# A change to a kernel

A Trainium2 kernel in raw Bass for eight cores. Each change is traced through the code before it is run; then its result is given, and at the end why.

## The inputs

The reference program's inputs, by name, type and shape, before any split over the cores:

~~~text
L0_attn_hidden_states: float32 [8, 1024, 128]
L0_attn_norm_w: float32 [128]
L0_attn_norm_b: float32 [128]
L0_attn_in_proj_w: float32 [512, 128]
L0_attn_conv_w: float32 [256, 1, 4]
L0_attn_conv_b: float32 [256]
L0_attn_x_proj_w: float32 [96, 256]
L0_attn_dt_proj_w: float32 [256, 64]
L0_attn_dt_proj_b: float32 [256]
L0_attn_A_log: float32 [256, 16]
L0_attn_D: float32 [256]
L0_attn_out_proj_w: float32 [128, 256]
L0_ffn_mix_kernel: float32 [3, 128]
L0_ffn_W1: float32 [9, 128, 32]
L0_ffn_b1: float32 [9, 32]
L0_ffn_W2: float32 [9, 32, 128]
L0_ffn_b2: float32 [9, 128]
L0_ffn_Wo1: float32 [128, 32]
L0_ffn_bo1: float32 [32]
L0_ffn_Wo2: float32 [32, 9]
L0_ffn_bo2: float32 [9]
L0_ffn_gamma: float32 [128]
L0_ffn_beta: float32 [128]
~~~

## The kernel

This version passes the check below. Parts that the changes do not touch are left out, as marked.

~~~python
import numpy as np
import concourse.bass as bass
from concourse import mybir
from contextlib import ExitStack
f32 = mybir.dt.float32
bf16 = mybir.dt.bfloat16
ALU = mybir.AluOpType
ACT = mybir.ActivationFunctionType
AX = mybir.AxisListType
CORES, SEQ, DM = 8, 1024, 128
DI, DS, DC, DR = 256, 16, 4, 64
PATHS, PW = 9, 32
P = 128
TILES = SEQ // P
BLK = DI // P
DW = 32
NP = P // DW
J = P // DW
NG = DS // NP
EPS = 1e-5
CH = [152, 248, 248, 248, 128]
NC = len(CH)
TM = max(CH)
START = [sum(CH[:c]) for c in range(NC + 1)]
W = BLK * NG
UNITS = NC * W
DVE_N = (0, 1)
ST_RING = 3
YC_RING = 4
SUM_LAG = 2
AHEAD = 2
TR_TILES = [(0, 2), (2, 4), (4, 6), (6, 7), (7, 8)]
OUT_TILES = [(0, 1), (1, 3), (3, 5), (5, 7), (7, 8)]
FFN_TILES = [None, (0, 2), (2, 4), (4, 6), (6, 8)]
FFNS = [c for c in range(NC) if FFN_TILES[c]]
HEAD = dict(ident=P, wxz=2 * DI, convb=BLK, normw=1, normb=1, alog=BLK * J * NG, dpar=BLK, mix=3, b1=3,
            wo2=PATHS, bo2=PATHS, desc=PATHS)
MID = dict(xpw=BLK * (DR + 2 * DS), dtw=DI, bsel=2 * P, ssum=DW)
TAIL = dict(wo=BLK * DM, w1=PATHS * PW + PW, w2=3 * DM, gamma=DM, beta=DM, pathsel=3 * P)
BEFORE = dict(TRANSPOSE=-12, PROJ_XA=-11, PROJ_XB=-10, SILU=-10, PROJ_DBL=-9, PROJ_DT=-8, SOFT=-7, POOL_SOFT=-6,
              PROJ_Z=-7, PROJ_B=-3)
PAST = dict(GATE0=-3, GATE1=1, OUT=2, STAT1=2, ROOT1=3, NORM1=3, X1T=4, X1B=4, MIX=5, HB=6, HA=7, HA_ACT=7,
            SCORES=7, CHOOSE=7, CHOICE=8, KEEP=9, DVE_KEEP=9, SECOND=10, STAT2=10, ROOT2=11, NORM2=11, ROOT3=12,
            NORM3=12)
LATE = 2
STEPS = UNITS + 14
BANK = dict(transpose=0, x=0, dbl=0, dt=0, z=0, out=1, x1t=1, mix=1, HB=1, HA=0, scores=1, choice=1, MA=0, MB=1, Y=0)
PROLOGUE = [("transpose", 0, 0), ("xa", 0, 0), ("xb", 0, 1), ("transpose", 1, 0), ("dbl", 0, 1), ("dt", 0, 1),
            ("x", 1, 0), ("z", 0, 1), ("z", 1, 0)]
def before(c, name):
    return W * c + BEFORE[name] + LATE * (c == 1 and name != "PROJ_B")
def past(c, name):
    return W * (c + 1) + PAST[name]
def bank_orders():
    order = [(i - 100, 0, 0, name, c, bank) for i, (name, c, bank) in enumerate(PROLOGUE)]
    done = [(name, c) for name, c, _ in PROLOGUE]
    for c in range(NC):
        jobs = [("dt", "PROJ_DT"), ("dbl", "PROJ_DBL"), ("x", "PROJ_XA"), ("z", "PROJ_Z"), ("transpose", "TRANSPOSE")]
# ... lines 59 to 68 left out
BANK_JOBS = bank_orders()
JOB_AT = {job: (b, i) for b, jobs in enumerate(BANK_JOBS) for i, job in enumerate(jobs)}
LN_GROUPS = [[(0, 2), (2, 4), (4, 8)], OUT_TILES, [t for t in FFN_TILES if t], [t for t in FFN_TILES if t]]
def unit(s):
    return s // W, s // NG % BLK, s % NG
def on_dve(s):
    return s % NG in DVE_N
def dve_made(s):
    return sum(on_dve(i) for i in range(s + 1))
def pool_made(s):
    return s + 1 - dve_made(s)
class Steps:
    def __init__(self, eng, sem):
        self.eng, self.sem, self.count = eng, sem, 0
    def did(self, ins):
        ins.then_inc(self.sem, 1)
        self.count += 1
    def wait(self):
        self.eng.wait_ge(self.sem, self.count)
def build(nc, x_in, head_in, convw_in, mid_in, tail_in, out):
    x_tok = x_in.rearrange("(n p) m -> p n m", p=P)
    out_tok = out.rearrange("(n p) m -> p n m", p=P)
    dt_dram = [nc.dram_tensor(f"dt_rows{c}", [DW, J * BLK * CH[c]], f32, kind="Internal").ap() for c in range(NC)]
    du_dram = [nc.dram_tensor(f"du_rows{c}", [DW, J * BLK * CH[c]], f32, kind="Internal").ap() for c in range(NC)]
    bc_dram = [nc.dram_tensor(f"bc_rows{c}", [NP, 2 * NG * CH[c]], f32, kind="Internal").ap() for c in range(NC)]
    with ExitStack() as ctx:
        def sb(name, shape, dt=f32):
            return ctx.enter_context(nc.sbuf_tensor(name, shape, dt))
        def ps(name, shape, dt=f32):
            return ctx.enter_context(nc.psum_tensor(name, shape, dt))
        def sem(name):
            return ctx.enter_context(nc.semaphore(name))
# ... lines 101 to 103 left out
        def part(tile, widths, name):
            names = list(widths)
            start = sum(widths[n] for n in names[:names.index(name)])
            return tile[:, start:start + widths[name]]
# ... lines 108 to 115 left out
        convr = sb("convr", [1, DC * DI])
        wcx = sb("wcx", [P, DC, DI])
# ... lines 118 to 122 left out
        ones = sb("ones", [1, P])
# ... lines 124 to 131 left out
        zs = sb("zs", [P, BLK, SEQ])
# ... lines 133 to 160 left out
        dec = [ps(f"dec{i}", [P, 1024]) for i in range(2)]
        by_bank = ps("by_bank", [P, 1024])
# ... lines 163 to 165 left out
        head_loaded = sem("head_loaded")
        convr_loaded = sem("convr_loaded")
        mid_loaded = sem("mid_loaded")
        tail_loaded = sem("tail_loaded")
        pads_ready = sem("pads_ready")
# ... lines 171 to 174 left out
        conv_full = sem("conv_full")
# ... lines 176 to 188 left out
        bc_loaded = [sem(f"bc_loaded{c}") for c in range(NC)]
        dt_loaded = [sem(f"dt_loaded{c}") for c in range(NC)]
        du_loaded = [sem(f"du_loaded{c}") for c in range(NC)]
        rep_full = sem("rep_full")
        rep_copied = sem("rep_copied")
        b_full = sem("b_full")
        u_ready = sem("u_ready")
        z_ready = sem("z_ready")
# ... lines 197 to 203 left out
        dve_prod = sem("dve_prod")
# ... lines 205 to 219 left out
        block = ctx.enter_context(nc.Block())
        def tok(c):
            return slice(START[c], START[c + 1])
        def full(name, c):
            b, i = JOB_AT[name, c]
            return bank_full[b], i + 1
        def freed(name, c):
            b, i = JOB_AT[name, c]
            return bank_free[b], i + 1
        def bank_of(name, c):
            return banks[JOB_AT[name, c][0]]
        def free_sem(name, c):
            return bank_free[JOB_AT[name, c][0]]
        def full_sem(name, c):
            return bank_full[JOB_AT[name, c][0]]
        def x_jobs(c):
            return [("xa", c), ("xb", c)] if c == 0 else [("x", c)]
        def packed(tile, c):
            return tile[:, 0:BLK * CH[c]].rearrange("p (k t) -> p k t", k=BLK)
        def replicas(tile, c):
            return tile[:, c % 2, 0:J * BLK * CH[c]].rearrange("p (j k t) -> p j k t", j=J, k=BLK)
        def bc_of(c):
            return bc_rep[:, c % 2, 0:2 * NG * CH[c]].rearrange("p (w n t) -> p w n t", w=2, n=NG)
        def segments(s):
            t = CH[s // W]
            return st[:, s % (ST_RING * NG), 0:J * (1 + t)].rearrange("p (j t) -> p j t", j=J)
        def decays_of(s):
            t = CH[s // W]
            return dec[s % 2][:, 0:J * (1 + t)].rearrange("p (j t) -> p j t", j=J)
        def products_of(s):
            t = CH[s // W]
            return yc[:, s % YC_RING, 0:J * t].rearrange("p (j t) -> p j t", j=J)
        def y_of(c):
            return y_bank[:, 0:CH[c]]
        def halves(bank, t):
            return bank[:, 0:BLK * t].rearrange("p (k t) -> p k t", k=BLK)
        def first_rep(bank):
            return bank[:, :].rearrange("p (j t) -> p j t", j=J)[:, :, 0:CH[0]]
        @block.sync
        def _(sp):
            sp.dma_start(xt[:, 0:2, :], x_tok[:, 0:2, :]).then_inc(x_loaded[0], 16)
            sp.dma_start(convr[:, :], convw_in.unsqueeze(0).rearrange("o i d -> o (i d)")).then_inc(convr_loaded, 16)
            sp.dma_start(head[:, :], head_in).then_inc(head_loaded, 16)
            sp.dma_start(xt[:, 2:4, :], x_tok[:, 2:4, :]).then_inc(x_loaded[1], 16)
            sp.dma_start(mid[:, :], mid_in).then_inc(mid_loaded, 16)
            sp.dma_start(xt[:, 4:, :], x_tok[:, 4:, :]).then_inc(x_loaded[2], 16)
            sp.dma_start(tail[:, :], tail_in).then_inc(tail_loaded, 16)
            def store_bc(c):
                sp.wait_ge(*freed("dbl", c))
                sp.dma_start(bc_dram[c].rearrange("n (w t) -> (n w) t", w=2 * NG),
                             xd[DR:DR + 2 * DS, c % 2, 0:CH[c]]).then_inc(bc_stored, 16)
            def replicate_bc(c):
                sp.wait_ge(bc_stored, 16 * (c + 1))
                if c >= 2:
                    sp.wait_ge(pool_prod, pool_made(W * (c - 1) - 1))
                    sp.wait_ge(cmul_done, W * (c - 1))
                sp.dma_start(bc_rep[:, c % 2, 0:2 * NG * CH[c]],
                             bc_dram[c].unsqueeze(1).broadcast_to([NP, DW, 2 * NG * CH[c]])
                             ).then_inc(bc_loaded[c], 16)
            def store_dt(c):
                sp.wait_ge(dt_ready, c + 1)
                sp.dma_start(dt_dram[c].rearrange("d (j q) -> (d j) q", j=J), dtv[:, 0:BLK * CH[c]]).then_inc(dt_stored, 16)
            def store_du(c):
                sp.wait_ge(du_ready, c + 1)
                sp.dma_start(du_dram[c].rearrange("d (j q) -> (d j) q", j=J), duv[:, 0:BLK * CH[c]]).then_inc(du_stored, 16)
            def spread(tile, dram, c, loaded):
                if c > 0:
                    sp.dma_start(tile[:, c % 2, 0:J * BLK * CH[c]],
                                 dram[c].unsqueeze(0).broadcast_to([NP, DW, J * BLK * CH[c]])).then_inc(loaded[c], 16)
                    return
                for n in range(NP):
                    sp.dma_start(replicas(tile, c)[DW * n:DW * (n + 1), :, 1, :],
                                 dram[c].rearrange("d (j k t) -> d j k t", j=J, k=BLK)[:, :, 1, :]
                                 ).then_inc(loaded[c], 16)
            def replicate_dt(c):
                sp.wait_ge(dt_stored, 16 * (c + 1))
                if c >= 2:
                    sp.wait_ge(decay_done, W * (c - 1))
                spread(dt_rep, dt_dram, c, dt_loaded)
            def replicate_du(c):
                sp.wait_ge(du_stored, 16 * (c + 1))
                if c >= 2:
                    sp.wait_ge(dve_prod, dve_made(W * (c - 1) - 1))
                    sp.wait_ge(pool_prod, pool_made(W * (c - 1) - 1))
                spread(du_rep, du_dram, c, du_loaded)
            def store(c):
                a, b = FFN_TILES[c]
                sp.wait_ge(out_ready, FFNS.index(c) + 1)
                sp.dma_start(out_tok[:, a:b, :], y_out[:, a:b, :]).then_inc(out_stored, 16)
# ... lines 309 to 325 left out
        def _(pe):
            mm = nc.tensor.matmul
            def take(name, c):
                b, i = JOB_AT[name, c]
                if i > 0:
                    pe.wait_ge(bank_free[b], i)
                return banks[b]
            def transpose_tokens(c):
                pe.wait_ge(hn_ready, min(c, 2) + 1)
                bank = take("transpose", c)
                a, b = TR_TILES[c]
                for i, t in enumerate(range(a, b)):
                    last = nc.tensor.transpose(bank[:, i * P:(i + 1) * P], hn[:, t, :], ident[:, :])
                last.then_inc(full_sem("transpose", c), 1)
            def convolve(c, k, cols):
                for i in range(DC):
                    last = mm(cols, wcx[:, i, k * P:(k + 1) * P], ht[:, START[c] + i:START[c + 1] + i],
                              start=i == 0, stop=i == DC - 1)
                return last
            def project_first_x(k):
                name = ("xa", "xb")[k]
                bank = take(name, 0)
                pe.wait_ge(*freed("transpose", 0))
                pe.wait_ge(wcx_ready, k + 1)
                pe.wait_ge(pads_ready, 1)
                convolve(0, k, bank[:, 0:CH[0]]).then_inc(full_sem(name, 0), 1)
            def project_xa(c):
                bank = halves(take("x", c), CH[c])
                pe.wait_ge(*freed("transpose", c))
                convolve(c, 0, bank[:, 0, :])
            def project_xb(c):
                bank = halves(bank_of("x", c), CH[c])
                convolve(c, 1, bank[:, 1, :]).then_inc(full_sem("x", c), 1)
            def project_z(c):
                bank = halves(take("z", c), CH[c])
                for k in range(BLK):
                    last = mm(bank[:, k, :], wxz[:, DI + k * P:DI + (k + 1) * P],
                              ht[:, DC - 1 + START[c]:DC - 1 + START[c + 1]], start=True, stop=True)
                last.then_inc(full_sem("z", c), 1)
            def project_dbl(c):
                if c == 0:
                    pe.wait_ge(mid_loaded, 16)
                bank = take("dbl", c)
                for job in x_jobs(c):
                    pe.wait_ge(*freed(*job))
                for k in range(BLK):
                    last = mm(bank[0:DR + 2 * DS, 0:CH[c]], xpw[:, k, :], u[:, k, tok(c)],
                              start=k == 0, stop=k == BLK - 1)
                last.then_inc(full_sem("dbl", c), 1)
            def project_dt(c):
                bank = halves(take("dt", c), CH[c])
                pe.wait_ge(*freed("dbl", c))
                rows = DR + 2 * DS + 1
                for k in range(BLK):
                    last = mm(bank[:, k, :], dtw[0:rows, k * P:(k + 1) * P], xd[0:rows, c % 2, 0:CH[c]],
                              start=True, stop=True)
                last.then_inc(full_sem("dt", c), 1)
            def replicate_first(tile, bank):
                for j in range(J):
                    last = mm(first_rep(bank)[:, j, :], selrep[:, j, :, :].rearrange("p n d -> p (n d)"),
                              packed(tile, 0)[:, 0, :], start=True, stop=True)
                last.then_inc(rep_full, 1)
            def project_b(c):
                pe.wait_ge(*freed("dbl", c))
                if c == 0:
                    pe.wait_ge(rep_copied, 2)
                else:
                    pe.wait_ge(dve_prod, dve_made(W * c - 1))
                for i in range(len(DVE_N)):
                    last = mm(b_bank[:, i * CH[c]:(i + 1) * CH[c]], bsel[DR:DR + 2 * DS, i, :],
                              xd[DR:DR + 2 * DS, c % 2, 0:CH[c]], start=True, stop=True)
                last.then_inc(b_full, 1)
            def sum_states(s):
                c, k, n = unit(s)
                y = y_of(c)
                if n == 0:
                    if s == 0:
                        pe.wait_ge(diag_ready, 1)
                    else:
                        pe.wait_ge(gate_done, s // NG)
                    mm(y, diag_d[:, k, :], u[:, k, tok(c)], start=True, stop=False)
                pe.wait_ge(cmul_done, s + 1)
                for j in range(J):
                    last = mm(y_bank[DW * j:DW * j + DW, 0:CH[c]], ssum[:, :], products_of(s)[:, j, :],
                              start=False, stop=n == NG - 1)
                last.then_inc(ysum_done, 1)
            def project_out(c):
# ... lines 413 to 415 left out
                a, b = OUT_TILES[c]
                pe.wait_ge(x_loaded[0 if b <= 2 else 1 if b <= 4 else 2], 16)
                pe.wait_ge(gate_done, BLK * (c + 1))
                for i, t in enumerate(range(a, b)):
# ... lines 420 to 424 left out
            def transpose_x1(c):
                bank = take("x1t", c)
                pe.wait_ge(*freed("out", c))
                a, b = OUT_TILES[c]
                for i, t in enumerate(range(a, b)):
                    last = nc.tensor.transpose(bank[:, i * P:(i + 1) * P], x1[:, t, :], ident[:, :])
                last.then_inc(full_sem("x1t", c), 1)
            def mix_tokens(c):
                bank = take("mix", c)
                pe.wait_ge(*freed("x1t", c))
                if c == FFNS[0]:
                    pe.wait_ge(mix_ready, 1)
                a = FFN_TILES[c][0] * P
                for i in range(3):
                    last = mm(bank[:, 0:2 * P], diag_mix[:, i, :], x1t[:, a + i:a + i + 2 * P],
                              start=i == 0, stop=i == 2)
                last.then_inc(full_sem("mix", c), 1)
            def hidden_last(c):
                bank = take("HB", c)
                pe.wait_ge(*freed("mix", c))
                mm(bank[0:2 * PW, 0:2 * P], w1[:, 2 * P:2 * P + 2 * PW], xm[:, :], start=True, stop=True
                   ).then_inc(full_sem("HB", c), 1)
            def hidden(c):
                bank = halves(take("HA", c), 2 * P)
                pe.wait_ge(*freed("mix", c))
                for k in range(2):
                    last = mm(bank[:, k, :], w1[:, k * P:(k + 1) * P], xm[:, :], start=True, stop=True)
                last.then_inc(full_sem("HA", c), 1)
            def scores(c):
                bank = take("scores", c)
                pe.wait_ge(*freed("HB", c))
                for i in range(2):
                    last = mm(bank[:, i * PATHS:(i + 1) * PATHS], tanh_t[PW:2 * PW, i * P:(i + 1) * P],
                              wo2[PW:2 * PW, :], start=True, stop=True)
                last.then_inc(full_sem("scores", c), 1)
            def choice(c):
                bank = take("choice", c)
                pe.wait_ge(*freed("scores", c))
                for i in range(2):
                    last = mm(bank[PW:PW + PATHS, i * P:(i + 1) * P], hot[:, i, :], ident[:, :], start=True, stop=True)
                last.then_inc(full_sem("choice", c), 1)
            def masks(c):
                bank = halves(take("MA", c), 2 * P)
                pe.wait_ge(choice_copied, FFNS.index(c) + 1)
                if c == FFNS[0]:
                    pe.wait_ge(pathsel_ready, 1)
                for k in range(2):
                    last = mm(bank[:, k, :], pathsel[PW:PW + PATHS, k, :], oh_t[PW:PW + PATHS, :],
                              start=True, stop=True)
                last.then_inc(full_sem("MA", c), 1)
                bank = take("MB", c)
                mm(bank[0:PW, 0:2 * P], pathsel[PW:PW + PATHS, 2, 0:PW], oh_t[PW:PW + PATHS, :],
                   start=True, stop=True).then_inc(full_sem("MB", c), 1)
            def second(c):
                bank = take("Y", c)
                pe.wait_ge(*freed("MA", c))
                pe.wait_ge(*freed("MB", c))
                a, b = FFN_TILES[c]
                for i, t in enumerate(range(a, b)):
                    cols, span = bank[:, i * DM:(i + 1) * DM], slice(i * P, (i + 1) * P)
                    mm(cols, ident[:, :], x1[:, t, :], start=True, stop=False)
                    for k in range(2):
                        mm(cols, hid[:, k, span], w2[:, k, :], start=False, stop=False)
                    last = mm(cols, hid8[0:PW + PATHS, span], w2[0:PW + PATHS, 2, :], start=False, stop=True)
                last.then_inc(full_sem("Y", c), 1)
            pe.wait_ge(warm_ready, 1)
            for _ in range(2):
                mm(y_bank, warm[:, 0:P], warm, start=True, stop=True)
            pe.wait_ge(ones_ready, 1)
            pe.wait_ge(convr_loaded, 16)
            for i in range(2):
                last = mm(dec[0][:, 512 * i:512 * (i + 1)], ones[:, :], convr[:, 512 * i:512 * (i + 1)],
                          start=True, stop=True)
            last.then_inc(conv_full, 1)
            pe.wait_ge(head_loaded, 16)
            transpose_tokens(0)
            project_first_x(0)
            project_first_x(1)
            transpose_tokens(1)
            project_dbl(0)
            project_dt(0)
            project_xa(1)
            pe.wait_ge(selrep_ready, 1)
            pe.wait_ge(dt_ready, 1)
            replicate_first(dtv, dec[1])
            pe.wait_ge(du_ready, 1)
            replicate_first(duv, by_bank)
            project_b(0)
            project_xb(1)
            project_z(0)
            project_z(1)
            for s in range(STEPS):
                if 0 <= s - SUM_LAG < UNITS:
                    sum_states(s - SUM_LAG)
                for c in range(1, NC):
                    if s == before(c, "PROJ_B"):
                        project_b(c)
                for c in range(NC):
                    if c in FFNS:
                        if s == past(c, "KEEP"):
# ... lines 525 to 544 left out
                for c in range(1, NC):
                    if s == before(c, "PROJ_DBL"):
                        project_dbl(c)
                for c in range(2, NC):
                    if s == before(c, "PROJ_XA"):
                        project_xa(c)
                for c in range(2, NC):
                    if s == before(c, "PROJ_XB"):
                        project_xb(c)
                for c in range(2, NC):
                    if s == before(c, "PROJ_Z"):
                        project_z(c)
                for c in range(2, NC):
                    if s == before(c, "TRANSPOSE"):
                        transpose_tokens(c)
        @block.scalar
        def _(act):
            table = nc.scalar.preload_act_table_set
            activate = nc.scalar.activation
            steps = Steps(act, act_step)
            def copy_transposed(c):
                act.wait_ge(*full("transpose", c))
                a, b = TR_TILES[c]
                activate(ht[:, DC - 1 + P * a:DC - 1 + P * b], bank_of("transpose", c)[:, 0:P * (b - a)], ACT.Identity,
                         scale=normw[:, 0:1], bias=normb[:, 0:1]).then_inc(free_sem("transpose", c), 1)
            def silu_first_x(k):
                name = ("xa", "xb")[k]
                act.wait_ge(*full(name, 0))
                activate(u[:, k, tok(0)], bank_of(name, 0)[:, 0:CH[0]], ACT.Silu, bias=convb[:, k:k + 1]
                         ).then_inc(free_sem(name, 0), 1)
            def silu_x(c):
                act.wait_ge(*full("x", c))
                bank = halves(bank_of("x", c), CH[c])
                for k in range(BLK):
                    last = activate(u[:, k, tok(c)], bank[:, k, :], ACT.Silu, bias=convb[:, k:k + 1])
                last.then_inc(free_sem("x", c), 1)
            def copy_z(c):
                act.wait_ge(*full("z", c))
                activate(zs[:, :, tok(c)], halves(bank_of("z", c), CH[c]), ACT.Copy).then_inc(free_sem("z", c), 1)
            def silu_z(c):
                act.wait_ge(*freed("z", c))
                activate(zs[:, :, tok(c)], zs[:, :, tok(c)], ACT.Silu).then_inc(z_ready, 1)
            def copy_dbl(c):
                act.wait_ge(*full("dbl", c))
                if c >= 2:
                    act.wait_ge(bc_stored, 16 * (c - 1))
                    act.wait_ge(b_full, c - 1)
                activate(xd[0:DR + 2 * DS, c % 2, 0:CH[c]], bank_of("dbl", c)[0:DR + 2 * DS, 0:CH[c]], ACT.Copy
                         ).then_inc(free_sem("dbl", c), 1)
            def softplus_parts(c):
                act.wait_ge(*full("dt", c))
                if c >= 1:
                    act.wait_ge(dt_stored, 16 * c)
                    act.wait_ge(du_ready, c)
                bank = halves(bank_of("dt", c), CH[c])
                steps.did(activate(sp_y[:, :, 0:CH[c]], bank, ACT.Abs))
                steps.wait()
                activate(sp_y[:, :, 0:CH[c]], sp_y[:, :, 0:CH[c]], ACT.Exp, scale=-1.0).then_inc(sp_exp, 1)
                act.wait_ge(sp_exp, c + 1)
                activate(sp_ln[:, :, 0:CH[c]], sp_y[:, :, 0:CH[c]], ACT.Ln, bias=1.0).then_inc(sp_log, 1)
                activate(packed(dtv, c), bank, ACT.Relu).then_inc(free_sem("dt", c), 1)
            def copy_first(tile, bank, i):
                act.wait_ge(rep_full, i + 1)
                activate(replicas(tile, 0)[:, :, 0, :], first_rep(bank), ACT.Copy).then_inc(rep_copied, 1)
            def decays(s):
                c, k, n = unit(s)
                if s == 0:
                    act.wait_ge(a_ready, 1)
                    act.wait_ge(consts_ready, 1)
                    act.wait_ge(rep_copied, 1)
                if s == (NG if c == 0 else W * c):
                    act.wait_ge(dt_loaded[c], 16 * (1 if c else NP))
                if s >= 2:
                    act.wait_ge(scan_done, s - 1)
                cols = decays_of(s)
                if s % W < 2 and (c == 0 or CH[c] != CH[c - 1]):
                    activate(cols[:, :, 0], zeros[:, :], ACT.Copy)
                for j in range(J):
                    last = activate(cols[:, j, 1:], replicas(dt_rep, c)[:, j, k, :], ACT.Exp,
                                    scale=a_cols[:, J * k + j, n:n + 1])
                last.then_inc(decay_done, 1)
            def inverse_root(i, group):
                a, b = group
                v = rs[i][:, 1, a:b]
                act.wait_ge(mv_ready[i], LN_GROUPS[i].index(group) + 1)
                steps.did(activate(v, mv[i][:, a:b, 1], ACT.Ln, bias=eps[:, 0:1]))
                steps.wait()
                activate(rs[i][:, 0, a:b], v, ACT.Exp, scale=-0.5).then_inc(rs_ready[i], 1)
            def copy_x1t(c):
                act.wait_ge(*full("x1t", c))
                a, b = OUT_TILES[c]
                activate(x1t[:, 1 + P * a:1 + P * b], bank_of("x1t", c)[:, 0:P * (b - a)], ACT.Copy
                         ).then_inc(free_sem("x1t", c), 1)
            def copy_mixed(c):
                act.wait_ge(*full("mix", c))
                activate(xm[:, :], bank_of("mix", c)[:, 0:2 * P], ACT.Copy).then_inc(free_sem("mix", c), 1)
            def copy_last_hidden(c):
                act.wait_ge(*full("HB", c))
                if c > FFNS[0]:
                    act.wait_ge(*full("Y", c - 1))
                bank = bank_of("HB", c)
                activate(hid8[0:PW, :], bank[0:PW, 0:2 * P], ACT.Identity, bias=b1[0:PW, 2:3])
                activate(tanh_t[PW:2 * PW, :], bank[PW:2 * PW, 0:2 * P], ACT.Tanh, bias=b1[PW:2 * PW, 2:3]
                         ).then_inc(free_sem("HB", c), 1)
            def copy_hidden(c):
                act.wait_ge(*full("HA", c))
                if c > FFNS[0]:
                    act.wait_ge(*full("Y", c - 1))
                bank = halves(bank_of("HA", c), 2 * P)
                for k in range(2):
                    last = activate(hid[:, k, :], bank[:, k, :], ACT.Identity, bias=b1[:, k:k + 1])
                last.then_inc(free_sem("HA", c), 1)
            def copy_choice(c):
                act.wait_ge(*full("choice", c))
                rows = slice(PW, PW + PATHS)
                activate(oh_t[rows, :], bank_of("choice", c)[rows, 0:2 * P], ACT.Copy).then_inc(choice_copied, 1)
                activate(hid8[rows, :], bank_of("choice", c)[rows, 0:2 * P], ACT.Copy
                         ).then_inc(free_sem("choice", c), 1)
            windows = sorted({before(c, "SILU") for c in range(1, NC)} | {past(c, "HB") for c in FFNS})
            def z_window(c):
                if c < 2:
                    return before(1, "SILU")
                return min(w for w in windows if w > before(c, "PROJ_Z"))
            def silus(s):
                if s not in windows:
                    return
                table("silu_and_others")
                for c in FFNS:
                    if s == past(c, "HB"):
                        copy_last_hidden(c)
                for c in range(1, NC):
                    if s == before(c, "SILU"):
                        silu_x(c)
                for c in range(NC):
                    if s == z_window(c):
                        if c < 2:
                            copy_z(c)
                        silu_z(c)
                table("natural_log_exp_and_others")
            table("silu_and_others")
            act.wait_ge(head_loaded, 16)
            copy_transposed(0)
            silu_first_x(0)
            silu_first_x(1)
            copy_transposed(1)
            table("natural_log_exp_and_others")
            act.wait_ge(consts_ready, 1)
            activate(ln_one[:, :], zeros[:, 0:1], ACT.Ln, bias=1.0).then_inc(ln_one_ready, 1)
            activate(a_neg[:, :], a_neg[:, :], ACT.Exp).then_inc(a_exp, 1)
            copy_dbl(0)
            softplus_parts(0)
            copy_first(dt_rep, dec[1], 0)
            decays(0)
            copy_first(du_rep, by_bank, 1)
            for s in range(STEPS):
                if s + 1 < UNITS:
                    decays(s + 1)
                for c in range(NC):
                    if c in FFNS:
                        if s == past(c, "ROOT3"):
# ... lines 705 to 714 left out
                        copy_x1t(c)
                    if s == past(c, "ROOT1"):
                        inverse_root(1, OUT_TILES[c])
                silus(s)
                for c in range(1, NC):
                    if s == before(c, "PROJ_DT"):
                        softplus_parts(c)
                    if s == before(c, "PROJ_DBL"):
                        copy_dbl(c)
                    if c > 1 and s == before(c, "PROJ_Z"):
                        copy_z(c)
                    if c > 1 and s == before(c, "TRANSPOSE"):
                        copy_transposed(c)
        @block.gpsimd
        def _(pool):
            tt, ts = nc.gpsimd.tensor_tensor, nc.gpsimd.tensor_scalar
            steps = Steps(pool, pool_step)
            def inverse_root(i, group):
                a, b = group
                v = rs[i][:, 1, a:b]
                pool.wait_ge(mv_ready[i], LN_GROUPS[i].index(group) + 1)
                steps.did(ts(v, mv[i][:, a:b, 1], EPS, None, ALU.add))
                steps.wait()
                tt(rs[i][:, 0, a:b], v, neg_half[:, a:b], ALU.pow).then_inc(rs_ready[i], 1)
            def product_with_b(s):
                c, k, n = unit(s)
                first = min(i for i in range(NG) if not on_dve(i))
                if s % W == first:
                    pool.wait_ge(bc_loaded[c], 16)
                if s == first:
                    pool.wait_ge(rep_copied, 2)
                if s == (NG if c == 0 else W * c) + first:
                    pool.wait_ge(du_loaded[c], 16 * (1 if c else NP))
                if s >= ST_RING * NG:
                    pool.wait_ge(cmul_done, s - ST_RING * NG + 1)
                    pool.wait_ge(h_saved, s // NG - ST_RING + 1)
                tt(segments(s)[:, :, 1:], replicas(du_rep, c)[:, :, k, :],
                   bc_of(c)[:, 0, n, :].unsqueeze(1).broadcast_to([P, J, CH[c]]), ALU.mult
                   ).then_inc(pool_prod, 1)
            def save_states(s):
                c, k, n = unit(s)
                a, b = s // NG * NG % (ST_RING * NG), (s // NG + BLK) * NG % (ST_RING * NG)
                t, t2 = CH[c], CH[c + 1]
                pool.wait_ge(scan_done, s + 1)
                old = st[:, a:a + NG, 0:J * (1 + t)].rearrange("p n (j t) -> p n j t", j=J)
                new = st[:, b:b + NG, 0:J * (1 + t2)].rearrange("p n (j t) -> p n j t", j=J)
                nc.gpsimd.tensor_copy(new[:, :, :, 0], old[:, :, :, t]).then_inc(h_saved, 1)
            def times_c(s):
                c, k, n = unit(s)
                pool.wait_ge(scan_done, s + 1)
                if s % W == 0:
                    pool.wait_ge(bc_loaded[c], 16)
                if s >= YC_RING:
                    pool.wait_ge(ysum_done, s - YC_RING + 1)
                tt(products_of(s), segments(s)[:, :, 1:], bc_of(c)[:, 1, n, :].unsqueeze(1).broadcast_to([P, J, CH[c]]),
                   ALU.mult).then_inc(cmul_done, 1)
            def softplus_sum(c):
                dt, du = packed(dtv, c), packed(duv, c)
                pool.wait_ge(sp_small, c)
                pool.wait_ge(*freed("dt", c))
                tt(dt, dt, sp_t[:, :, 0:CH[c]], ALU.add).then_inc(dt_ready, 1)
                pool.wait_ge(dt_ready, c + 1)
                pool.wait_ge(du_stored, 16 * c)
                tt(du, dt, u[:, :, tok(c)], ALU.mult).then_inc(du_ready, 1)
            steps.did(nc.gpsimd.memset(neg_half[:, :], -0.5))
            nc.gpsimd.memset(zeros[:, :], 0.0)
            nc.gpsimd.memset(eps[:, :], EPS).then_inc(consts_ready, 1)
            steps.wait()
            inverse_root(0, LN_GROUPS[0][0])
            pool.wait_ge(head_loaded, 16)
            inverse_root(0, LN_GROUPS[0][1])
            by_row = ident.rearrange("p (d j) -> p j d", j=J)
            for j in range(J):
                last = nc.gpsimd.tensor_copy(selrep[:, j, :, :], by_row[:, j:j + 1, :].broadcast_to([P, NP, DW]))
            last.then_inc(selrep_ready, 1)
            for k in range(BLK):
                last = ts(diag_d[:, k, :].rearrange("p (j d) -> p j d", j=J), by_row, dpar[:, k:k + 1], None, ALU.mult)
            last.then_inc(diag_ready, 1)
# ... lines 793 to 803 left out
            for s in range(STEPS):
# ... lines 805 to 813 left out
                for c in range(NC):
                    if s == past(c, "X1B"):
                        a, b = OUT_TILES[c]
                        pool.wait_ge(*freed("out", c))
                        tt(x1b[:, a:b, :], x1[:, a:b, :], beta[:, :].unsqueeze(1).broadcast_to([P, b - a, DM]),
                           ALU.add).then_inc(x1b_ready, 1)
        @block.vector
        def _(dve):
            tt, ts, stt = nc.vector.tensor_tensor, nc.vector.tensor_scalar, nc.vector.scalar_tensor_tensor
            steps = Steps(dve, dve_step)
            def statistics(i, group, src):
                a, b = group
                for t in range(a, b):
                    last = nc.vector.bn_stats(bn[i][:, t, :], src(t))
                steps.did(last)
                steps.wait()
                for t in range(a, b):
                    last = nc.vector.bn_aggr(mv[i][:, t, :], bn[i][:, t, :])
                last.then_inc(mv_ready[i], 1)
            def root_ready(i, group):
                dve.wait_ge(rs_ready[i], LN_GROUPS[i].index(group) + 1)
            def normalise(i, t, dst, src):
                return ts(dst, src, mv[i][:, t, 0:1], rs[i][:, 0, t:t + 1], ALU.subtract, ALU.mult)
# ... lines 837 to 850 left out
            def softplus_first():
                dt, du = packed(dtv, 0), packed(duv, 0)
                steps.did(softplus_small(0))
                dve.wait_ge(*freed("dt", 0))
                steps.wait()
                tt(dt, dt, sp_t[:, :, 0:CH[0]], ALU.add).then_inc(dt_ready, 1)
                dve.wait_ge(dt_ready, 1)
                tt(du, dt, u[:, :, tok(0)], ALU.mult).then_inc(du_ready, 1)
            def product_with_b(s):
                c, k, n = unit(s)
                if s % W == 0:
                    dve.wait_ge(b_full, c + 1)
                if s == (NG if c == 0 else W * c):
                    dve.wait_ge(du_loaded[c], 16 * (1 if c else NP))
                if s >= ST_RING * NG:
                    dve.wait_ge(cmul_done, s - ST_RING * NG + 1)
                    dve.wait_ge(h_saved, s // NG - ST_RING + 1)
                i = DVE_N.index(n)
                tt(segments(s)[:, :, 1:], replicas(du_rep, c)[:, :, k, :],
                   b_bank[:, i * CH[c]:(i + 1) * CH[c]].unsqueeze(1).broadcast_to([P, J, CH[c]]), ALU.mult
                   ).then_inc(dve_prod, 1)
            def scan(s):
                c, k, n = unit(s)
                if s == 0:
                    dve.wait_ge(pads_ready, 1)
                if on_dve(s):
                    dve.wait_ge(dve_prod, dve_made(s))
                else:
                    dve.wait_ge(pool_prod, pool_made(s))
                if c > 0:
                    dve.wait_ge(h_saved, s // NG - BLK + 1)
                dve.wait_ge(decay_done, s + 1)
                size = J * (1 + CH[c])
                states = st[:, s % (ST_RING * NG), 0:size]
                nc.vector.tensor_tensor_scan(states, dec[s % 2][:, 0:size], states, 0.0, ALU.mult, ALU.add
                                             ).then_inc(scan_done, 1)
            def gate(c, k):
                dve.wait_ge(ysum_done, W * c + NG * (k + 1))
                dve.wait_ge(z_ready, c + 1)
                tt(g[:, k, tok(c)], y_of(c), zs[:, k, tok(c)], ALU.mult).then_inc(gate_done, 1)
            def out_source(c):
                a, b = OUT_TILES[c]
                bank = bank_of("out", c)
                return lambda t: bank[:, (t - a) * DM:(t - a + 1) * DM]
            def norm1_statistics(c):
                dve.wait_ge(*full("out", c))
                statistics(1, OUT_TILES[c], out_source(c))
            def norm1(c):
                root_ready(1, OUT_TILES[c])
                src = out_source(c)
                for t in range(*OUT_TILES[c]):
                    last = normalise(1, t, x1[:, t, :], src(t))
                last.then_inc(free_sem("out", c), 1)
            def choose(c):
                bank = bank_of("scores", c)
                wide = [P, 2, PATHS]
                raw, v, e = (bank[:, i:i + 2 * PATHS].rearrange("p (t n) -> p t n", t=2) for i in (0, 64, 128))
                top, first = (score_max[m][:, :] for m in range(2))
                dve.wait_ge(*full("scores", c))
                steps.did(tt(v, raw, bo2[:, :].unsqueeze(1).broadcast_to(wide), ALU.add))
                steps.wait()
# ... lines 912 to 919 left out
                tt(hot[:, :, :], e, first.unsqueeze(2).broadcast_to(wide), ALU.is_equal
                   ).then_inc(free_sem("scores", c), 1)
            def keep_chosen(c):
                dve.wait_ge(*full("MA", c))
                dve.wait_ge(*freed("HA", c))
                tt(hid[:, :, :], hid[:, :, :], halves(bank_of("MA", c), 2 * P), ALU.mult).then_inc(free_sem("MA", c), 1)
                dve.wait_ge(*full("MB", c))
                dve.wait_ge(*freed("HB", c))
                tt(hid8[0:PW, :], hid8[0:PW, :], bank_of("MB", c)[0:PW, 0:2 * P], ALU.mult
                   ).then_inc(free_sem("MB", c), 1)
            def second_source(c):
                a, b = FFN_TILES[c]
                bank = bank_of("Y", c)
                return lambda t: bank[:, (t - a) * DM:(t - a + 1) * DM]
            def norm2_statistics(c):
                dve.wait_ge(*full("Y", c))
                statistics(2, FFN_TILES[c], second_source(c))
            def norm2(c):
# ... lines 938 to 946 left out
                for t in range(a, b):
                    last = stt(s_[:, t, :], src(t), rs[2][:, 0, t:t + 1], x1b[:, t, :], ALU.mult, ALU.add)
                last.then_inc(free_sem("Y", c), 1)
                dve.wait_ge(*freed("Y", c))
                statistics(3, FFN_TILES[c], lambda t: s_[:, t, :])
            def norm3(c):
                root_ready(3, FFN_TILES[c])
                for t in range(*FFN_TILES[c]):
                    last = normalise(3, t, y_out[:, t, :], s_[:, t, :])
                last.then_inc(out_ready, 1)
# ... lines 957 to 962 left out
            for s in range(W):
                last = nc.vector.memset(segments(s)[:, :, 0], 0.0)
            last.then_inc(pads_ready, 1)
            def norm0_statistics(i):
                dve.wait_ge(x_loaded[i], 16)
                statistics(0, LN_GROUPS[0][i], lambda t: xt[:, t, :])
            def norm0(i):
                root_ready(0, LN_GROUPS[0][i])
                for t in range(*LN_GROUPS[0][i]):
                    last = normalise(0, t, hn[:, t, :], xt[:, t, :])
                last.then_inc(hn_ready, 1)
            norm0_statistics(0)
            norm0(0)
            dve.wait_ge(head_loaded, 16)
            dve.wait_ge(conv_full, 1)
            for k in range(BLK):
                cols = slice(k * P, (k + 1) * P)
                tt(wcx[:, :, cols], dec[0][:, :].rearrange("p (i d) -> p i d", i=DC)[:, :, cols],
                   wxz[:, cols].unsqueeze(1).broadcast_to([P, DC, P]), ALU.mult).then_inc(wcx_ready, 1)
            norm0_statistics(1)
            norm0(1)
            dve.wait_ge(a_exp, 1)
            ts(a_neg[:, :], a_neg[:, :], -1.0, None, ALU.mult).then_inc(a_ready, 1)
            softplus_first()
            norm0_statistics(2)
            dve.wait_ge(rep_copied, 2)
            product_with_b(0)
            for s in range(STEPS):
                if s + 1 < UNITS and on_dve(s + 1):
                    product_with_b(s + 1)
                if s < UNITS:
                    scan(s)
                if s == 0:
                    norm0(2)
                for c in range(NC):
# ... lines 998 to 1019 left out
def kernel(**inputs):
# ... lines 1021 to 1024 left out
    A = {k.replace("L0_", ""): _np.ascontiguousarray(v) for k, v in inputs.items()}
    F = _np.float32
    def blocks(v):
        return v.reshape((-1, 128) + v.shape[1:]).swapaxes(0, 1)
    def pack(*parts):
        return _np.ascontiguousarray(_np.concatenate([_np.asarray(v).reshape(128, -1) for v in parts], axis=1))
    def padded(rows, start, v):
        full = _np.zeros((rows,) + v.shape[1:], F)
        full[start:start + len(v)] = v
        return full
# ... lines 1035 to 1037 left out
    ch = _np.arange(256).reshape(2, 4, 32).transpose(0, 2, 1).reshape(256)
# ... lines 1039 to 1052 left out
    head = pack(
        _np.eye(128, dtype=F), win.T, blocks(A["attn_conv_b"][ch]), A["attn_norm_w"], A["attn_norm_b"],
        A["attn_A_log"].reshape(8, 32, 4, 4).transpose(3, 1, 0, 2), blocks(A["attn_D"][ch]),
        A["ffn_mix_kernel"].T, blocks(b1), padded(128, 32, A["ffn_Wo2"]), _np.broadcast_to(A["ffn_bo2"], (128, 9)),
        _np.broadcast_to(_np.arange(9, 0, -1).astype(F), (128, 9)))
    dtw = padded(128, 0, A["attn_dt_proj_w"][ch].T) + padded(128, 96, A["attn_dt_proj_b"][ch][None, :])
    mid = pack(xpw, dtw, bsel, ssum)
    tail = pack(blocks(A["attn_out_proj_w"].T), w1, blocks(w2), _np.broadcast_to(A["ffn_gamma"], (128, 128)),
                _np.broadcast_to(A["ffn_beta"], (128, 128)), pathsel)
    convw = _np.ascontiguousarray(A["attn_conv_w"][ch, 0, :].T)
    x = A["attn_hidden_states"]
    feeds = [dict(in_x=_np.ascontiguousarray(x[i]), in_head=head, in_convw=convw, in_mid=mid, in_tail=tail)
             for i in range(8)]
    nc = _bacc.Bacc("TRN2", target_bir_lowering=False, num_devices=8)
    args = [nc.dram_tensor(name, a.shape, _mybir.dt.float32, kind="ExternalInput").ap() for name, a in feeds[0].items()]
    args.append(nc.dram_tensor("out_y", (1024, 128), _mybir.dt.float32, kind="ExternalOutput").ap())
    build(nc, *args)
    r = _run(nc, feeds, core_ids=list(range(8)))
    return _np.stack([r.results[i]["out_y"] for i in range(8)])
~~~

## The check

Each version is built for the chip and then run in the instruction-level simulator with its race detector on. The run must end, and the outputs must be finite and agree with the reference within bounds. A version can fail by a data race, a semaphore race, a deadlock, NaN or inf, wrong values, a read of memory that it has not written, or a refusal by the build. The simulator fills memory that was never written with NaN and refuses most reads of bytes that still belong to an earlier tile. The race detector takes semaphore waits and drains, with what follows from them, as order. Queue order serves between TensorE's matmuls and transposes, except in the row-tile case below; on another engine it does not order a compute instruction's write after an earlier compute instruction's read, whatever the distance. It also counts as data races, when nothing orders them, two engines on one PSUM bank and 32-partition quadrant, reads included; two matmuls from different row tiles of one tiling mode into one bank and quadrant; and two Pool instructions in which different Q7 cores both read or both write the same 16 partitions, the cores being counted from each operand's start partition. A wait on an engine's compute instruction covers its earlier compute instructions. Most reads of SBUF or PSUM bytes last written under another tensor's name are refused, padding included.

## Change 1, to the kernel above

~~~diff
--- before.py
+++ after.py
@@ -45,8 +45,8 @@
 LATE = 2
 STEPS = UNITS + 14
 BANK = dict(transpose=0, x=0, dbl=0, dt=0, z=0, out=1, x1t=1, mix=1, HB=1, HA=0, scores=1, choice=1, MA=0, MB=1, Y=0)
-PROLOGUE = [("transpose", 0, 0), ("xa", 0, 0), ("xb", 0, 1), ("transpose", 1, 0), ("dbl", 0, 1), ("dt", 0, 1),
-            ("x", 1, 0), ("z", 0, 1), ("z", 1, 0)]
+PROLOGUE = [("transpose", 0, 0), ("xa", 0, 0), ("xb", 0, 1), ("dbl", 0, 0), ("z", 0, 1), ("transpose", 1, 1),
+            ("dt", 0, 0), ("x", 1, 1)]
 def before(c, name):
     return W * c + BEFORE[name] + LATE * (c == 1 and name != "PROJ_B")
 def past(c, name):
@@ -258,7 +258,7 @@
         @block.sync
         def _(sp):
             sp.dma_start(xt[:, 0:2, :], x_tok[:, 0:2, :]).then_inc(x_loaded[0], 16)
-            sp.dma_start(convr[:, :], convw_in.unsqueeze(0).rearrange("o i d -> o (i d)")).then_inc(convr_loaded, 16)
+            sp.dma_start(convr[:, :], convw_in.unsqueeze(0)).then_inc(convr_loaded, 16)
             sp.dma_start(head[:, :], head_in).then_inc(head_loaded, 16)
             sp.dma_start(xt[:, 2:4, :], x_tok[:, 2:4, :]).then_inc(x_loaded[1], 16)
             sp.dma_start(mid[:, :], mid_in).then_inc(mid_loaded, 16)
@@ -380,6 +380,9 @@
                     last = mm(bank[:, k, :], dtw[0:rows, k * P:(k + 1) * P], xd[0:rows, c % 2, 0:CH[c]],
                               start=True, stop=True)
                 last.then_inc(full_sem("dt", c), 1)
+            def spread_taps(k):
+                half = slice(DC * P * k, DC * P * (k + 1))
+                mm(dec[0][:, half], ones[:, :], convr[:, half], start=True, stop=True).then_inc(conv_full, 1)
             def replicate_first(tile, bank):
                 for j in range(J):
                     last = mm(first_rep(bank)[:, j, :], selrep[:, j, :, :].rearrange("p n d -> p (n d)"),
@@ -389,6 +392,7 @@
                 pe.wait_ge(*freed("dbl", c))
                 if c == 0:
                     pe.wait_ge(rep_copied, 2)
+                    pe.wait_ge(dve_prod, len(DVE_N))
                 else:
                     pe.wait_ge(dve_prod, dve_made(W * c - 1))
                 for i in range(len(DVE_N)):
@@ -492,16 +496,15 @@
                 mm(y_bank, warm[:, 0:P], warm, start=True, stop=True)
             pe.wait_ge(ones_ready, 1)
             pe.wait_ge(convr_loaded, 16)
-            for i in range(2):
-                last = mm(dec[0][:, 512 * i:512 * (i + 1)], ones[:, :], convr[:, 512 * i:512 * (i + 1)],
-                          start=True, stop=True)
-            last.then_inc(conv_full, 1)
+            spread_taps(0)
             pe.wait_ge(head_loaded, 16)
             transpose_tokens(0)
+            spread_taps(1)
             project_first_x(0)
             project_first_x(1)
+            project_dbl(0)
+            project_z(0)
             transpose_tokens(1)
-            project_dbl(0)
             project_dt(0)
             project_xa(1)
             pe.wait_ge(selrep_ready, 1)
@@ -509,10 +512,8 @@
             replicate_first(dtv, dec[1])
             pe.wait_ge(du_ready, 1)
             replicate_first(duv, by_bank)
+            project_xb(1)
             project_b(0)
-            project_xb(1)
-            project_z(0)
-            project_z(1)
             for s in range(STEPS):
                 if 0 <= s - SUM_LAG < UNITS:
                     sum_states(s - SUM_LAG)
@@ -551,7 +552,7 @@
                 for c in range(2, NC):
                     if s == before(c, "PROJ_XB"):
                         project_xb(c)
-                for c in range(2, NC):
+                for c in range(1, NC):
                     if s == before(c, "PROJ_Z"):
                         project_z(c)
                 for c in range(2, NC):
@@ -605,6 +606,8 @@
                 activate(packed(dtv, c), bank, ACT.Relu).then_inc(free_sem("dt", c), 1)
             def copy_first(tile, bank, i):
                 act.wait_ge(rep_full, i + 1)
+                if i == 1:
+                    act.wait_ge(dve_prod, len(DVE_N))
                 activate(replicas(tile, 0)[:, :, 0, :], first_rep(bank), ACT.Copy).then_inc(rep_copied, 1)
             def decays(s):
                 c, k, n = unit(s)
@@ -662,8 +665,6 @@
                          ).then_inc(free_sem("choice", c), 1)
             windows = sorted({before(c, "SILU") for c in range(1, NC)} | {past(c, "HB") for c in FFNS})
             def z_window(c):
-                if c < 2:
-                    return before(1, "SILU")
                 return min(w for w in windows if w > before(c, "PROJ_Z"))
             def silus(s):
                 if s not in windows:
@@ -675,23 +676,25 @@
                 for c in range(1, NC):
                     if s == before(c, "SILU"):
                         silu_x(c)
-                for c in range(NC):
+                for c in range(1, NC):
                     if s == z_window(c):
-                        if c < 2:
-                            copy_z(c)
                         silu_z(c)
                 table("natural_log_exp_and_others")
-            table("silu_and_others")
-            act.wait_ge(head_loaded, 16)
-            copy_transposed(0)
-            silu_first_x(0)
-            silu_first_x(1)
-            copy_transposed(1)
             table("natural_log_exp_and_others")
             act.wait_ge(consts_ready, 1)
             activate(ln_one[:, :], zeros[:, 0:1], ACT.Ln, bias=1.0).then_inc(ln_one_ready, 1)
+            inverse_root(0, LN_GROUPS[0][0])
+            act.wait_ge(head_loaded, 16)
             activate(a_neg[:, :], a_neg[:, :], ACT.Exp).then_inc(a_exp, 1)
+            copy_transposed(0)
+            table("silu_and_others")
+            silu_first_x(0)
+            silu_first_x(1)
+            act.wait_ge(*full("z", 0))
+            activate(zs[:, :, tok(0)], halves(bank_of("z", 0), CH[0]), ACT.Silu).then_inc(free_sem("z", 0), 1)
+            table("natural_log_exp_and_others")
             copy_dbl(0)
+            copy_transposed(1)
             softplus_parts(0)
             copy_first(dt_rep, dec[1], 0)
             decays(0)
@@ -721,7 +724,7 @@
                         softplus_parts(c)
                     if s == before(c, "PROJ_DBL"):
                         copy_dbl(c)
-                    if c > 1 and s == before(c, "PROJ_Z"):
+                    if s == before(c, "PROJ_Z"):
                         copy_z(c)
                     if c > 1 and s == before(c, "TRANSPOSE"):
                         copy_transposed(c)
@@ -780,7 +783,6 @@
             nc.gpsimd.memset(zeros[:, :], 0.0)
             nc.gpsimd.memset(eps[:, :], EPS).then_inc(consts_ready, 1)
             steps.wait()
-            inverse_root(0, LN_GROUPS[0][0])
             pool.wait_ge(head_loaded, 16)
             inverse_root(0, LN_GROUPS[0][1])
             by_row = ident.rearrange("p (d j) -> p j d", j=J)
@@ -858,7 +860,15 @@
                 tt(du, dt, u[:, :, tok(0)], ALU.mult).then_inc(du_ready, 1)
             def product_with_b(s):
                 c, k, n = unit(s)
-                if s % W == 0:
+                if s == 0:
+                    dve.wait_ge(pads_ready, 1)
+                    dve.wait_ge(rep_full, 2)
+                    dve.wait_ge(bc_loaded[0], 16)
+                if s < NG:
+                    tt(segments(s)[:, :, 1:], first_rep(by_bank),
+                       bc_of(0)[:, 0, n, :].unsqueeze(1).broadcast_to([P, J, CH[0]]), ALU.mult).then_inc(dve_prod, 1)
+                    return
+                if s == (NG if c == 0 else W * c):
                     dve.wait_ge(b_full, c + 1)
                 if s == (NG if c == 0 else W * c):
                     dve.wait_ge(du_loaded[c], 16 * (1 if c else NP))
@@ -886,7 +896,9 @@
                                              ).then_inc(scan_done, 1)
             def gate(c, k):
                 dve.wait_ge(ysum_done, W * c + NG * (k + 1))
-                dve.wait_ge(z_ready, c + 1)
+                dve.wait_ge(*freed("z", c))
+                if c > 0:
+                    dve.wait_ge(z_ready, c)
                 tt(g[:, k, tok(c)], y_of(c), zs[:, k, tok(c)], ALU.mult).then_inc(gate_done, 1)
             def out_source(c):
                 a, b = OUT_TILES[c]
@@ -974,10 +986,10 @@
             norm0_statistics(0)
             norm0(0)
             dve.wait_ge(head_loaded, 16)
-            dve.wait_ge(conv_full, 1)
             for k in range(BLK):
                 cols = slice(k * P, (k + 1) * P)
-                tt(wcx[:, :, cols], dec[0][:, :].rearrange("p (i d) -> p i d", i=DC)[:, :, cols],
+                dve.wait_ge(conv_full, k + 1)
+                tt(wcx[:, :, cols], dec[0][:, :].rearrange("p (k i d) -> p k i d", k=BLK, i=DC)[:, k, :, :],
                    wxz[:, cols].unsqueeze(1).broadcast_to([P, DC, P]), ALU.mult).then_inc(wcx_ready, 1)
             norm0_statistics(1)
             norm0(1)
@@ -985,7 +997,6 @@
             ts(a_neg[:, :], a_neg[:, :], -1.0, None, ALU.mult).then_inc(a_ready, 1)
             softplus_first()
             norm0_statistics(2)
-            dve.wait_ge(rep_copied, 2)
             product_with_b(0)
             for s in range(STEPS):
                 if s + 1 < UNITS and on_dve(s + 1):
@@ -1059,7 +1070,7 @@
     mid = pack(xpw, dtw, bsel, ssum)
     tail = pack(blocks(A["attn_out_proj_w"].T), w1, blocks(w2), _np.broadcast_to(A["ffn_gamma"], (128, 128)),
                 _np.broadcast_to(A["ffn_beta"], (128, 128)), pathsel)
-    convw = _np.ascontiguousarray(A["attn_conv_w"][ch, 0, :].T)
+    convw = _np.ascontiguousarray(A["attn_conv_w"][ch, 0, :].reshape(2, 128, 4).swapaxes(1, 2)).reshape(1024)
     x = A["attn_hidden_states"]
     feeds = [dict(in_x=_np.ascontiguousarray(x[i]), in_head=head, in_convw=convw, in_mid=mid, in_tail=tail)
              for i in range(8)]
~~~

### Trace

1. The hunks in order:
- PROLOGUE: bank 0 now has transpose0, xa0, dbl0, dt0; bank 1 has xb0, z0, transpose1, x1. z1 leaves the prologue.
- `convr` DMA: 1-D source, `[1,1024]`.
- `spread_taps(k)`: one 512-column matmul into `dec[0]`, one `conv_full` increment each.
- `project_b(0)`: extra wait `dve_prod` 2.
- PE prologue reordered; `project_z(1)` goes to the loop.
- `copy_first` i=1 waits `dve_prod` 2.
- ACT: z windows start at c=1, prologue rewritten, z0 read by Silu straight from PSUM, first `inverse_root` taken over from Pool, `copy_z(1)` in the loop.
- DVE: products 0 and 1 read `by_bank` and `bc_rep`; gate waits `freed("z", c)` and `z_ready` c; wcx loop waits `conv_full` k+1; the `rep_copied` wait is removed.
- Host: `convw` flattened as (k, i, d).

2. Convolution taps. Host: (256,4) → (2,128,4) → (2,4,128) → 1024, order k,i,d. DVE reads `"p (k i d) -> p k i d"` with 2·4·128 = 1024, giving [P,4,128] for each k, equal in shape to `wcx[:, :, cols]`. `convw_in.unsqueeze(0)` is [1,1024], as is `convr`. Half k is 512 fp32 = 2048 bytes, one bank. DVE may read half 0 while PE writes half 1: different banks. For k=1 DVE waits `conv_full` 2. ACT's first write of `dec[0]`, in `decays(0)`, waits `a_ready`, issued by DVE after wcx; closed.

3. Bank 0: PE takes transpose0 (no wait), xa0 (free≥1), dbl0 (≥2), dt0 (≥3). ACT frees in the order copy_transposed(0), silu xa, copy_dbl(0), Relu. Bank 1: xb0 (none), z0 (≥1), transpose1 (≥2), x1 (≥3). ACT frees silu xb, Silu z0, copy_transposed(1), silu_x(1). PE order is t0, xa, xb, dbl0, z0, t1, dt0, xa1. ACT order is t0, xa, xb, z0, dbl0, t1, softplus. Each ACT wait needs only a PE job whose own waits are freed earlier; no cycle.

4. Data for the reordered jobs. `project_z(0)` reads `ht` columns 3..154, tokens 0..151; transpose0 wrote tokens 0..255 and PE waited its free. `project_xa(1)` reads columns 152..402, covered once transpose1 is freed (tokens to 511), apart from the leading pad used only by c=0. x1's two halves, columns 0..247 and 248..495, have no other bank 1 job between them; the second `start` clears bits, not the finished data.

5. First inverse root on ACT. It waits `consts_ready` (eps), then `mv_ready[0]` ≥ 1, then Ln, `steps.wait`, Exp, `rs_ready[0]`. Could Pool's increment meet DVE's wait for 1? Pool's group 1 waits `mv_ready[0]` ≥ 2, which DVE raises after `norm0(0)`, behind that very wait. For ≥ 2, ACT's increment therefore precedes Pool's. No semaphore race. Pool still has `steps.wait()` for `neg_half`. Act step counts: 1 here, 2 at softplus 0, kept by the object.

6. Start-up cycle check. DVE statistics(0) → ACT root → DVE `norm0(0)` → PE transpose0 → `spread_taps(1)` → DVE wcx → PE xa, xb. DVE then does statistics(1) → Pool root → `norm0(1)` → PE transpose1. DVE next waits `a_exp`, which ACT issues before `copy_transposed(0)`. Everything is reachable. Identity under the natural-log set: the Trainium skill says cheap functions such as relu, copy and identity are in every set.

7. `by_bank` products. The allocations of `b_bank`, `y_bank` and `banks` are left out. `dec` takes 4 of 8 banks and `by_bank` 2; `project_b` waiting for `rep_copied` 2 agrees with `b_bank` and `y_bank` being its halves and `banks` the other two. `replicate_first(duv, by_bank)` gives `rep_full` 2; DVE product 0 waits it and `bc_loaded[0]`. Shapes: `first_rep` [P,4,152], `bc_of(0)[:,0,n,:]` broadcast to [P,4,152], output segments [P,4,152]. One input is PSUM and one SBUF, legal for VectorE. The stored rows go `(n w)` with w=2·NG, B and C for all four n, so n=0 and 1 are there.

8. Does ACT's read of `by_bank` collide with DVE's? The Trainium skill says even two reads by different engines on one bank and quadrant raise PSUM_COLLISION. ACT waits `dve_prod` 2; DVE issues product 0, then product 1 at s=0 before `scan(0)`, neither needing that ACT copy. Products 0 and 1 finish, then ACT reads. PE's next writes, `project_b(0)` and the later `sum_states(0)`, sit behind `rep_copied` 2 and `dve_prod` 2. `project_xb(1)` goes to a job bank.

9. The removed DVE `rep_copied` wait. Products 0 and 1 no longer read `du_rep`; products 4 and 5 read its k=1 part behind `du_loaded[0]` 64, and `b_bank` behind `b_full` 1. Pool's products 2 and 3 keep `rep_copied` 2. ACT's own write of `dec[1]` in `decays(1)` follows its read by the wait `rep_copied` 1 in `decays(0)`.

10. New DVE reads of `bc_rep` slot 0 against `replicate_bc(2)`, which waits `pool_prod` and `cmul_done` 8. cmul 0 needs `scan_done` 1; scan 0 is behind products 0 and 1 on DVE, and a wait covers earlier instructions. Ordered. `dve_prod` still counts one per DVE unit, so 4 before `project_b(1)`, as `dve_made(7)` says.

11. z1 in the loop: `before(1,"PROJ_Z")` = 8−7+2 = 3. Bank 0 then sees dbl1 (s=1), dt1 (2), z1 (3), transpose2 (4), x2 (5), the same order in PE and ACT. The part of `bank_orders` that fills this is left out; the printed `jobs` list holds `("z","PROJ_Z")` and `done` no longer holds z1. Windows from SILU are 0, 6, 14, 22; `z_window(1)` = 6, z2: 9 → 14, z3: 17 → 22, z4: 25 → 30. `z_ready` is then c at chunk c, matching the gate. For c=0, `freed("z",0)` is bank 1 count 2, raised by the Silu itself, and count 2 cannot come from a later job because each later take waits for it.

12. Cycle near s=0: ACT `copy_first(1)` → PE `project_b(0)`; ACT silu_x(1) at s=0 needs `project_xb(1)`, which PE issues before `project_b(0)`. DVE product 0 depends on SP for `bc_loaded[0]`; the SP sequence is left out, but the printed functions for c=0 wait only on dbl0 and the store. No cycle in printed lines.

13. Weighing: no fault was found. The riskiest new access is DVE's read of both `by_bank` banks beside ACT's copy, closed by `act.wait_ge(dve_prod, len(DVE_N))`. What risk remains lies in the unseen bank order and SP order. The forecast is a pass.

Verdict before the run: it passes the check (chance of passing: 88 in 100).

### Result

The version passed the check.

## Why change 1 passed

A near version failed with a data race:

~~~text
PsumBankConflict: PSUM bank conflict (core 0): DVE READ(by_bank) and the earlier Activation READ(by_bank) both use PSUM bank 4, partitions 0-31, and nothing orders them: the earlier instruction is Activation instruction #21 and engine DVE is only synchronized with Activation instructions through #14.
Prior Instruction I-794 : ACT Activation wait:S[rep_full]>=2 out=[dt.float32@du_rep_set:[[3968, 128], [304, 4], [1, 152]]] in=[dt.float32@by_bank_set:[[1024, 128], [256, 4], [1, 152]], 0, 1, 0] func=ActivationFunctionType.Copy  update:S[rep_copied]++1
[cut]
~~~

From that version to this one:

~~~diff
--- before.py
+++ after.py
@@ -607,4 +607,6 @@
             def copy_first(tile, bank, i):
                 act.wait_ge(rep_full, i + 1)
+                if i == 1:
+                    act.wait_ge(dve_prod, len(DVE_N))
                 activate(replicas(tile, 0)[:, :, 0, :], first_rep(bank), ACT.Copy).then_inc(rep_copied, 1)
             def decays(s):
~~~

The weakest place is the new early product. In this version `product_with_b(0)` and `product_with_b(1)` on DVE read `first_rep(by_bank)` once `rep_full` reaches 2. ACT's `copy_first(du_rep, by_bank, 1)` reads the same PSUM region on that same count. In the near version nothing stands between these two readers. The message names that pair: DVE READ and Activation READ (I-794, waiting only for `rep_full` >= 2) on PSUM bank 4, partitions 0-31, with DVE synchronized only through Activation instruction #14 while the copy is #21.

The added `if i == 1: act.wait_ge(dve_prod, len(DVE_N))` holds the copy until both DVE products are complete. Neither product needs that copy, so no cycle forms. PE's next writes to the region, in `project_b(0)` and after it in `sum_states(0)`, come behind `rep_copied` 2 and `dve_prod` 2.

The deciding rule is one engine at a time per PSUM bank and 32-partition quadrant, reads against reads included. The check, the message and the Trainium skill's PSUM page agree on it. In the kernel before the change DVE took these products from `replicas(du_rep, c)` and `b_bank` after `dve.wait_ge(rep_copied, 2)`, so ACT was the only reader of that replica in PSUM. Neither version was run on a chip.

The trace in hindsight. The forecast was right. Step 8 decided it: it asked whether ACT's and DVE's reads of `by_bank` collide, and closed it with the `dve_prod` 2 wait that the near version lacks. Recounted: `dve_made(7)` is 4, `du_loaded[0]` reaches 64, `before(1,"PROJ_Z")` is 3 and its Silu window 6. Step 7 inferred the layout of `b_bank` and `y_bank` from left-out lines, step 11 leaned on the hidden part of `bank_orders`, and step 12 on the hidden SP sequence. The pass settles the doubts about bank order and SP order for the simulator.

To carry over. When a consumer is moved from an SBUF copy to the PSUM source of that copy, check that the engine making the copy and the new reader are ordered by a semaphore, since two reads by different engines in one bank and quadrant already conflict.
